# A change to a kernel

A Trainium2 kernel in raw Bass. Each change is traced through the code before it is run; then its result is given, and at the end why.

## The inputs

From the reference program:

~~~python
kernel_name = 'mk_hybrid_d2_jaxref_r8_2926e0'
~~~

The reference program's inputs, by name, type and shape:

~~~text
L0_attn_a_x: float32 [1, 2048, 128]
L0_attn_a_w_qkv: float32 [384, 128]
L0_attn_a_w_out: float32 [128, 128]
L0_attn_a_q_norm_w: float32 [8]
L0_attn_a_k_norm_w: float32 [8]
L0_attn_b_W_qk: float32 [128, 256]
L0_attn_b_b_qk: float32 [256]
L0_attn_b_W_v: float32 [128, 256]
L0_attn_b_b_v: float32 [256]
L0_attn_b_W_g: float32 [128, 256]
L0_attn_b_b_g: float32 [256]
L0_attn_b_W_o: float32 [256, 128]
L0_attn_b_b_o: float32 [128]
L0_ffn_Win: float32 [128, 64]
L0_ffn_bin_: float32 [64]
L0_ffn_W1: float32 [64, 16]
L0_ffn_b1: float32 [64, 16]
L0_ffn_W2: float32 [64, 16]
L0_ffn_b2: float32 [64]
L0_ffn_Wout: float32 [64, 128]
L0_ffn_bout: float32 [128]
L1_attn_a_W_qkv: float32 [384, 128]
L1_attn_a_W_out: float32 [128, 128]
L1_attn_b_time_decay: float32 [128]
L1_attn_b_time_first: float32 [128]
L1_attn_b_time_mix_k: float32 [1, 1, 128]
L1_attn_b_time_mix_v: float32 [1, 1, 128]
L1_attn_b_time_mix_r: float32 [1, 1, 128]
L1_attn_b_Wk: float32 [128, 128]
L1_attn_b_Wv: float32 [128, 128]
L1_attn_b_Wr: float32 [128, 128]
L1_attn_b_Wo: float32 [128, 128]
L1_ffn_ln1_w: float32 [128]
L1_ffn_ln1_b: float32 [128]
L1_ffn_ln2_w: float32 [128]
L1_ffn_ln2_b: float32 [128]
L1_ffn_conv_w: float32 [128, 1, 3]
L1_ffn_attn_w: float32 [128, 384]
L1_ffn_proj_w: float32 [128, 128]
L1_ffn_router_w: float32 [128, 4]
L1_ffn_expert_wv: float32 [4, 128, 1024]
L1_ffn_expert_proj: float32 [4, 512, 128]
~~~

## The kernel

This version passes the check below. Parts that the changes do not touch are left out, as marked.

~~~python
import numpy as np
import concourse.bass as bass
from concourse import mybir
from contextlib import ExitStack
F32 = mybir.dt.float32
BF16 = mybir.dt.bfloat16
ACT = mybir.ActivationFunctionType
ALU = mybir.AluOpType
AX = mybir.AxisListType
T, C, H = 2048, 128, 16
P = 128
NT = T // P
D = C // H
BANK = 512
QC = BANK // P
NQ = T // BANK
NEG = -1e30
PARTS = 3
KROWS = PARTS * PARTS * D
SHIFT = 2
VD = 16
M0, INNER = 64, 16
E, DFF = 4, 512
class Counter:
    def __init__(self, sem):
        self.sem, self.sent = sem, 0
    def at(self, n):
        return n + self.sent if self.sent else n
    def done(self, n):
        self.sent += n
class Kernel:
    def __init__(self, nc, ctx):
        self.nc, self.ctx, self.counters, self.count = nc, ctx, {}, 0
    def counter(self, name):
        if name not in self.counters:
            self.counters[name] = Counter(self.ctx.enter_context(self.nc.semaphore(name)))
        return self.counters[name]
    def sb(self, name, shape, dtype=F32, ctx=None):
        self.count += 1
        return (ctx or self.ctx).enter_context(self.nc.sbuf_tensor(f"{name}_{self.count}", shape, dtype))
    def ps(self, name, shape, ctx, dtype=F32):
        self.count += 1
        return ctx.enter_context(self.nc.psum_tensor(f"{name}_{self.count}", shape, dtype))
class Chain:
    def __init__(self, eng, counter):
        self.eng, self.counter, self.n = eng, counter, 0
    def __call__(self, ins):
        self.n += 1
        ins.then_inc(self.counter.sem, 1)
        self.eng.wait_ge(self.counter.sem, self.counter.at(self.n))
def bcast(ap, axis, n):
    a = ap.unsqueeze(axis)
    shape = list(a.shape)
    shape[axis] = n
    return a.broadcast_to(shape)
def load_stage(k, d, w):
    nc = k.nc
# ... lines 58 to 64 stand in the diff
            (w["raw"][:, 0:3, :], d["L0_attn_a_w_qkv"].rearrange("(b p) c -> p b c", p=P)),
            (w["raw"][:, 3, :], d["L0_attn_a_w_out"]),
            (maskf[:], d["c_mask_qk"]),
            (w["ident"][:], d["c_ident"]),
# ... lines 69 to 73 left out
        with nc.Block() as block:
            @block.sync
            def _(sp):
                with nc.allow_non_contiguous_dma(reason="per-channel vectors"):
                    for dst, src in plain:
                        sp.dma_start(dst, src).then_inc(loaded.sem, 16)
                sp.wait_ge(loaded.sem, loaded.at(16 * len(plain)))
            @block.tensor
            def _(pe):
                pe.wait_ge(loaded.sem, loaded.at(16 * len(plain)))
                for b in range(QC):
                    ins = nc.tensor.transpose(tp[:, b * P:(b + 1) * P], w["raw"][:, b, :], w["ident"][:])
                ins.then_inc(turned.sem, 1)
            @block.scalar
            def _(act):
                act.wait_ge(turned.sem, turned.at(1))
# ... lines 90 to 106 stand in the diff
    plain = [
        (w["raw"][:, 4:7, :], d["L1_attn_a_W_qkv"].rearrange("(b p) c -> p b c", p=P)),
        (w["raw"][:, 7, :], d["L1_attn_a_W_out"]),
# ... lines 110 to 142 left out
        (w["expert_wv"][:], d["L1_ffn_expert_wv"].rearrange("e c f -> c e f")),
        (w["expert_proj"][:], d["L1_ffn_expert_proj"].rearrange("e (b p) c -> p e b c", p=P)),
    ]
    for half in range(2):
        at = slice(half * M0, half * M0 + M0)
# ... lines 148 to 156 left out
def layer_norm(k, src, dst, ident, dst_t=None, affine=None, eps=1e-5):
    nc = k.nc
    with ExitStack() as ctx:
# ... lines 160 to 163 left out
        shift = k.sb("ln_shift", [P, NT], F32, ctx)
        tp = k.ps("ln_t", [P, NQ, BANK], ctx)
        step, var_ready, std_ready, scale_ready = (k.counter("ln_" + n) for n in ("step", "var", "std", "scale"))
        names = ("dve", "act")
        rows, turned, kept = ([k.counter(f"ln_{what}_{n}") for n in names] for what in ("rows", "turned", "kept"))
        half = NQ // 2
        with nc.Block() as block:
            @block.vector
            def _(dve):
# ... lines 173 to 182 left out
                nc.vector.scalar_tensor_tensor(shift[:], mv[:, :, 0], -1.0, rstd[:], ALU.mult, ALU.mult).then_inc(scale_ready.sem, 1)
                for q in range(half):
# ... lines 185 to 187 left out
                    ins.then_inc(rows[0].sem, 1)
# ... lines 189 to 197 left out
            def _(act):
# ... lines 199 to 201 left out
                for q in range(half, NQ):
                    for i in range(QC * q, QC * q + QC):
                        ins = nc.scalar.activation(dst[:, i, :], src[:, i, :], ACT.Identity, bias=shift[:, i:i + 1], scale=rstd[:, i:i + 1])
                    ins.then_inc(rows[1].sem, 1)
# ... lines 206 to 214 left out
            def _(pe):
                if dst_t is not None:
                    for n in range(half):
                        for who in range(2):
                            q = n + who * half
                            pe.wait_ge(rows[who].sem, rows[who].at(n + 1))
                            for i in range(QC):
                                ins = nc.tensor.transpose(tp[:, q, i * P:(i + 1) * P], dst[:, QC * q + i, :], ident[:])
                            ins.then_inc(turned[who].sem, 1)
# ... lines 224 to 239 left out
            def _(pe):
                for n, (src, dst, q) in enumerate(units):
                    if n >= 4:
                        pe.wait_ge(kept.sem, kept.at(n - 3))
                    for i in range(QC):
                        ins = nc.tensor.transpose(tp[:, n % 4, i * P:(i + 1) * P], src[:, QC * q + i, :], ident[:])
                    ins.then_inc(turned.sem, 1)
            @block.scalar
            def _(act):
                for n, (src, dst, q) in enumerate(units):
                    act.wait_ge(turned.sem, turned.at(n + 1))
                    nc.scalar.copy(dst[:, q * BANK:(q + 1) * BANK], tp[:, n % 4, :]).then_inc(kept.sem, 1)
# ... lines 252 to 291 left out
            def _(act):
                for n, (_, dst) in enumerate(units):
                    act.wait_ge(turned.sem, turned.at(n + 1))
                    nc.scalar.copy(dst, tp[:, n % 4, :]).then_inc(kept.sem, 1)
            @block.vector
            def _(dve):
                for i in range(NT):
                    dve.wait_ge(ready.sem, ready.at(i + 1))
                    nc.vector.tensor_tensor(x[:, i, :], out[:, i % 4, 0:C], x[:, i, :], ALU.add).then_inc(used.sem, 1)
# ... lines 301 to 304 left out
def project_stage(k, jobs, add_to=False):
    nc = k.nc
    with ExitStack() as ctx:
# ... lines 308 to 310 left out
        with nc.Block() as block:
            @block.tensor
            def _(pe):
                for n, ((chunks, dst, bias), i) in enumerate(units):
                    if n >= 8:
                        pe.wait_ge(kept.sem, kept.at(n - 7))
                    width = chunks[0][1].shape[-1]
                    for c, (x_t, wgt) in enumerate(chunks):
                        ins = nc.tensor.matmul(out[:, n % 8, 0:width], x_t[:, i * P:(i + 1) * P], wgt,
                                               start=(c == 0), stop=(c == len(chunks) - 1))
                    ins.then_inc(ready.sem, 1)
            @block.vector
            def _(dve):
                for n, ((chunks, dst, bias), i) in enumerate(units):
                    width = chunks[0][1].shape[-1]
                    dve.wait_ge(ready.sem, ready.at(n + 1))
                    o = out[:, n % 8, 0:width]
                    if add_to:
                        ins = nc.vector.tensor_tensor(dst[:, i, :], o, dst[:, i, :], ALU.add)
                    elif bias is not None:
                        ins = nc.vector.tensor_tensor(dst[:, i, :], o, bias, ALU.add)
                    else:
                        ins = nc.vector.tensor_copy(dst[:, i, :], o)
                    ins.then_inc(kept.sem, 1)
        ready.done(len(units))
        kept.done(len(units))
def qkv_stage(k, w, jobs, qkv, parts_dram, mode, loads=()):
# ... lines 338 to 341 left out
    NU = len(jobs) * QC
# ... lines 343 to 345 left out
    with ExitStack() as ctx:
# ... lines 347 to 352 left out
        loaded = k.counter("loaded")
# ... lines 354 to 362 left out
            tables = {n: (k.sb(f"cos_{n}", [P, NT, D], F32, ctx), k.sb(f"sin_{n}", [P, NT, D], F32, ctx)) for n in "qk"}
# ... lines 364 to 375 left out
            cos, sin = (t[:, tiles(c), :] for t in tables["qk"[s]])
# ... lines 377 to 382 left out
        def make_ready(eng, chain, s, c, tmp):
            if mode == "decay":
                xs = x_of(s, c).rearrange("p t (h d) -> p t h d", d=D)
                table = w["qdecay" if s == 0 else "kdecay"][:, tiles(c), :]
                last = eng.tensor_tensor(xs, xs, bcast(table, 3, D), ALU.mult)
            else:
                if c > 0:
                    eng.wait_ge(ready[s].sem, ready[s].at(c))
                last = rotate(eng, chain, s, c, tmp)
            if norm:
                chain(last)
            else:
                last.then_inc(ready[s].sem, 1)
        def normalise(eng, s, c):
            xs = x_of(s, c).rearrange("p t (h d) -> p t h d", d=D)
            eng.tensor_tensor(xs, xs, bcast(rms[:, c, :, s, :], 3, D), ALU.mult).then_inc(ready[s].sem, 1)
        with nc.Block() as block:
            @block.tensor
            def _(pe):
                def project(c):
                    for n in range(NU * c, NU * c + NU):
# ... lines 404 to 406 left out
                        width = chunks[0][1].shape[-1]
# ... lines 408 to 428 left out
            def copy_out(eng, copy, a, c):
                eng.wait_ge(turned[a].sem, turned[a].at(c + 1))
# ... lines 431 to 463 left out
            def cut_rest(eng, ops, s, c):
                if 0 <= c < NQ:
                    eng.wait_ge(rounded[0].sem, rounded[0].at(2 * c + s + 1))
                    ops.tensor_tensor(rest[:, c % 2, s], x_of(s, c), parts[:, c % 2, s, 0], ALU.subtract).then_inc(left[s].sem, 1)
            def cut_last(eng, ops, s, c):
                if 0 <= c < NQ:
                    eng.wait_ge(rounded[1].sem, rounded[1].at(2 * c + s + 1))
                    if c >= 2:
                        eng.wait_ge(turned[2].sem, turned[2].at(c - 1))
                    ops.tensor_tensor(parts[:, c % 2, s, 2], rest[:, c % 2, s], parts[:, c % 2, s, 1], ALU.subtract).then_inc(left[s].sem, 1)
            @block.vector
            def _(dve):
# ... lines 476 to 482 left out
                for n in range(NQ + 2):
# ... lines 484 to 503 left out
                    if n >= 2:
                        for a in range(PARTS):
# ... lines 506 to 526 left out
            def _(sp):
                with nc.allow_non_contiguous_dma(reason="per-channel vectors"):
                    for dst, src in loads:
                        sp.dma_start(dst, src).then_inc(loaded.sem, 16)
                for c in range(NQ):
                    for a in range(PARTS):
                        sp.wait_ge(copied[a].sem, copied[a].at(c + 1))
                    cols = slice(c * BANK, (c + 1) * BANK)
                    for s in range(2):
                        sp.dma_start(parts_dram[s][:, :, cols], turned_sb[:, s, :, cols]).then_inc(stored.sem, 16)
                sp.wait_ge(stored.sem, stored.at(16 * 2 * NQ))
                if loads:
                    sp.wait_ge(loaded.sem, loaded.at(16 * len(loads)))
        loaded.done(16 * len(loads))
# ... lines 541 to 546 left out
        for a in range(PARTS):
# ... lines 548 to 551 left out
        step_p.done(counts[1])
        if norm:
            weighted.done(1)
            for sig in (squared, ms_ready, rms_ready, inverted):
# ... lines 556 to 563 stand in the diff
    last = [max(t for t, (v, _) in enumerate(steps) if v == u) for u in range(len(UNITS))]
    stream, due = [], []
    for u, (_, j) in enumerate(UNITS):
        maxima = [("max", u, (h, s, c)) for s in range(QC) for c in range(j + 1) for h in range(HG)]
        stream += maxima[:LATE] if u else maxima
        if u:
            stream.append(("shift", u - 1, None))
# ... lines 571 to 577 stand in the diff
            for u in range(len(UNITS)):
                if t == last[u] + 3 and half == 1:
                    ring.append((t, half, "out", u, None))
            if t < 0:
# ... lines 582 to 585 left out
            while at < min(want, len(stream)) and t >= free[stream[at][1]]:
                ring.append((t, half) + stream[at])
                at += 1
    for u in range(len(UNITS)):
        if last[u] + 3 >= len(steps):
            ring.append((len(steps), 1, "out", u, None))
    assert at == len(stream)
    return steps, first, last, ring
LATE = 3
def attention_stage(k, w, v, parts_dram, scale, y):
    nc = k.nc
    STEPS, FIRST, LAST, RING = attention_plan()
    NU, NS = len(UNITS), len(STEPS)
    RBANKS, PSLOTS = 3, 6
# ... lines 600 to 607 stand in the diff
        mpart = k.sb("max_part", [P, 2, HG * QC, NQ], F32, ctx)
        mx = k.sb("row_max", [P, HG * QC], F32, ctx)
        mxb = k.sb("row_max_parts", [P, 2, SHIFT * HG * QC], BF16, ctx)
        mxt = k.sb("row_max_turned", [SHIFT * HG * QC, 2, P], BF16, ctx)
        ot = k.sb("out_turned", [P, BANK], F32, ctx)
        masked = k.sb("masked_scores", [P, 2, BANK], F32, ctx)
        rden = k.sb("inv_denominator", [P, 2, QC, HG], F32, ctx)
# ... lines 615 to 621 stand in the diff
        max_step, max_ready = k.counter("max_step"), k.counter("row_max_ready")
        scored, expd, pv_done = k.counter("scores_ready"), k.counter("probs_ready"), k.counter("pv_done")
        out_copied, cut = k.counter("pv_copied_out"), k.counter("probs_masked")
        v_cleared, v_ready, acc_cleared = k.counter("v_cleared"), k.counter("v_ready"), k.counter("acc_cleared")
        NL = PARTS * (HG + 1) * 16
        q_rows = parts_dram[0].rearrange("(h d) a t -> h a d t", d=D)
        k_rows = parts_dram[1].rearrange("(g h d) a t -> g (d a) h t", h=HG, d=D)
        OWN = [n for n, item in enumerate(RING) if item[2] == "max" and item[4][2] == UNITS[item[3]][1]]
        DIAG = [t for t, (u, kt) in enumerate(STEPS) if kt >= QC * UNITS[u][1]]
# ... lines 631 to 680 stand in the diff
                for n, t in enumerate(DIAG):
                    for hp in range(2):
                        pool.wait_ge(expd.sem, expd.at(2 * t + hp + 1))
                        tile = probs[:, (2 * t + hp) % PSLOTS, :, 0:P]
# ... lines 685 to 692 stand in the diff
                    act.wait_ge(pv_done.sem, pv_done.at(LAST[u] + 1))
                    if u >= 1:
                        at = [n for n, item in enumerate(RING) if item[2] == "out" and item[3] == u - 1][0]
                        act.wait_ge(stat_full.sem, stat_full.at(at + 1))
                    nc.scalar.copy(ot[:], acc[:]).then_inc(out_copied.sem, 1)
                for t in range(NS):
                    for hp in range(2):
                        n = 2 * t + hp
                        act.wait_ge(scored.sem, scored.at(n + 1))
                        if n >= PSLOTS:
                            act.wait_ge(pv_done.sem, pv_done.at((n - PSLOTS) // 2 + 1))
                        width = BANK - first_col(t)
                        nc.scalar.activation(probs[:, n % PSLOTS, :, 0:width], sc[hp][:, :, 0:width], ACT.Exp, scale=scale).then_inc(expd.sem, 1)
                        if hp == 0 and t - 2 in LAST:
                            copy_out(LAST.index(t - 2))
                copy_out(NU - 1)
            @block.tensor
# ... lines 710 to 720 stand in the diff
                    rows = SHIFT * HG * QC
                    nc.tensor.transpose(ring[n % RBANKS][0:rows, 0:P // 2].bitcast(BF16), mxb[:, u % 2, :], w["ident16"][:]).then_inc(stat_full.sem, 1)
                def out_unit(n, u):
                    for i in range(QC):
                        last = nc.tensor.transpose(ring[n % RBANKS][:, i * P:(i + 1) * P], ot[:, i * P:(i + 1) * P], w["ident"][:])
                    last.then_inc(stat_full.sem, 1)
                def fill_ring(t, half):
                    for n, (at, which, kind, u, arg) in enumerate(RING):
# ... lines 729 to 735 stand in the diff
                            pe.wait_ge(out_copied.sem, out_copied.at(u + 1))
                        if n >= RBANKS:
                            pe.wait_ge(stat_used.sem, stat_used.at(n + 1 - RBANKS))
                        if kind == "max":
                            max_unit(n, u, *arg)
                        elif kind == "shift":
                            shift_unit(n, u)
                        else:
# ... lines 744 to 755 stand in the diff
                    u, kt = STEPS[t]
                    g, j = UNITS[u]
                    f = first_col(t)
# ... lines 759 to 762 left out
                    for h in range(HG):
                        last = nc.tensor.matmul(acc[32 * h:32 * h + D + 1, f:BANK], v9[:, kt, g * HG + h, :], probs[:, (2 * t + h // 2) % PSLOTS, h % 2, 0:BANK - f],
                                                start=kt == 0, stop=kt == QC * j + QC - 1, tile_position=(0, 32 * h))
                    last.then_inc(pv_done.sem, 1)
                fill_ring(-1, 0)
                fill_ring(-1, 1)
                pe.wait_ge(minus_loaded.sem, minus_loaded.at(16))
                for hp in range(2):
                    scores(0, hp)
# ... lines 772 to 787 left out
            def _(dve):
                chain = Chain(dve, max_step)
                nc.vector.memset(minus[:], -1.0).then_inc(minus_ready.sem, 1)
                nc.vector.memset(acc[:], 0.0).then_inc(acc_cleared.sem, 1)
                def step(ins):
                    chain(ins)
                    dve.wait_ge(max_step.sem, max_step.at(chain.n))
                def max_unit(n, u, h, s, c):
                    j = UNITS[u][1]
                    col = h * QC + s
                    into = mpart[:, u % 2, col, c:c + 1]
                    if c == j:
                        width = (s + 1) * P
# ... lines 801 to 803 left out
                        nc.vector.tensor_tensor_reduce(masked[:, at % 2, 0:width], ring[n % RBANKS][:, 0:width], w["mask_row"][:, BANK - width:BANK], 1.0, NEG,
                                                       ALU.add, ALU.max, accum_out=into).then_inc(stat_used.sem, 1)
                    else:
                        nc.vector.reduce_max(into, ring[n % RBANKS][:], AX.X).then_inc(stat_used.sem, 1)
                    if (h, s, c) == (HG - 1, QC - 1, j):
                        dve.wait_ge(stat_used.sem, stat_used.at(n + 1))
# ... lines 810 to 823 stand in the diff
                    g, j = UNITS[u]
                    o = ring[n % RBANKS][:].rearrange("p (t h x) -> p t h x", h=HG, x=32)
                    step(nc.vector.reciprocal(rden[:, u % 2], o[:, :, :, D]))
                    dst = y[:, j * QC:(j + 1) * QC, g * HG * D:(g + 1) * HG * D].rearrange("p t (h d) -> p t h d", d=D)
                    nc.vector.tensor_tensor(dst, o[:, :, :, 0:D], bcast(rden[:, u % 2], 3, D), ALU.mult).then_inc(stat_used.sem, 1)
                for n, (_, _, kind, u, arg) in enumerate(RING):
                    dve.wait_ge(stat_full.sem, stat_full.at(n + 1))
                    if kind == "max":
                        max_unit(n, u, *arg)
                    elif kind == "shift":
                        shift_unit(n, u)
# ... lines 835 to 845 stand in the diff
        max_ready.done(NU)
        scored.done(2 * NS)
        expd.done(2 * NS)
        pv_done.done(NS)
        out_copied.done(NU)
        cut.done(2 * len(DIAG))
        for sig in (v_cleared, v_ready, acc_cleared):
            sig.done(1)
def spline_ffn_stage(k, w, xn_t, x):
    nc = k.nc
    HALF = T // 2
    with ExitStack() as ctx:
# ... lines 858 to 864 left out
        with nc.Block() as block:
            @block.tensor
            def _(pe):
# ... lines 868 to 874 left out
                for q in range(NQ):
                    half = q // 2
                    at = slice(half * M0, half * M0 + M0)
# ... lines 878 to 883 left out
            def _(act):
                for c in range(2):
                    act.wait_ge(fed.sem, fed.at(c + 1))
                    nc.scalar.activation(s2[:, c * BANK:(c + 1) * BANK], sp_in[:, c, :], ACT.Identity,
                                         bias=w["bin"][:, 0:1]).then_inc(s_ready.sem, 1)
                act.wait_ge(s_ready.sem, s_ready.at(2))
                for h in range(INNER):
                    if h >= 4:
                        act.wait_ge(summed.sem, summed.at(h - 3))
                    nc.scalar.activation(knot[:, h % 4, :], s2[:], ACT.Relu, bias=w["b1"][:, h:h + 1],
                                         scale=w["W1"][:, h:h + 1]).then_inc(knots.sem, 1)
            @block.gpsimd
            def _(pool):
                nc.gpsimd.tensor_tensor(x[:], x[:], bcast(w["bout"][:], 1, NT), ALU.add).then_inc(biased.sem, 1)
# ... lines 898 to 920 left out
def chunk_stage(k, w, kk, v, q_t, k_t, width, keep, out, inner=True):
# ... lines 922 to 926 left out
    with ExitStack() as ctx:
# ... lines 928 to 944 left out
        NS = 5 if inner else 1
        staged_k, staged_v = k.counter("tile_staged_k"), k.counter("tile_staged_v")
        with nc.Block() as block:
            @block.gpsimd
            def _(pool):
                def body(i, slot, first=False):
# ... lines 951 to 953 left out
                    if inner:
                        nc.gpsimd.tensor_copy(kts[:, slot, :], k_t[:, bass.ds(i * P, P)]).then_inc(staged.sem, 1)
                        pool.wait_ge(staged.sem, staged.at(i * NS + 1))
                        nc.gpsimd.tensor_tensor(qx[:, slot, 0:HP, :], bcast(qts[:, slot, :], 1, HP), bcast(w["headmask"][:, 0:HP], 2, P), ALU.mult).then_inc(staged.sem, 1)
                    if inner:
                        nc.gpsimd.tensor_copy(ks[:, slot, :], kk[:, bass.ds(i, 1), :]).then_inc(staged.sem, 1)
                        nc.gpsimd.tensor_copy(vs[:, slot, :, 0:width], v[:, bass.ds(i, 1), :].rearrange("p o (h e) -> p (o h) e", e=width)).then_inc(staged.sem, 1)
# ... lines 961 to 969 left out
            def _(pe):
                def scores(i, slot, first=False):
# ... lines 972 to 983 left out
                    nc.tensor.matmul(u_ps[:, 0:VW].rearrange("p (h e) -> p h e", e=width), ks[:, slot, :], vs[:, slot, :, 0:width], start=first, stop=True, skip_group_check=True).then_inc(u_ready.sem, 1)
# ... lines 985 to 993 left out
                def finish(i, slot, first_two=False):
# ... lines 995 to 998 left out
                    if inner:
                        pe.wait_ge(pv_copied.sem, pv_copied.at(i + 1))
                        rows = w["ident"][:].rearrange("p (g e) -> p g e", e=32)[:, :, 0:width]
# ... lines 1002 to 1021 left out
            def _(dve):
# ... lines 1023 to 1030 left out
                def body(i, slot, first_two=False, early=False, last=False, ahead=True):
                    par = slot % 2
                    if inner:
                        for b in range(NB):
# ... lines 1035 to 1037 left out
                            nc.vector.tensor_tensor(sm[:, par, b, :].rearrange("p (j t) -> p j t", t=P), st_ps[b][:].rearrange("p (j t) -> p j t", t=P),
                                                    bcast(w["keep_kq"][:], 1, QC), ALU.mult).then_inc(masked.sem, 1)
# ... lines 1040 to 1054 left out
            def _(act):
# ... lines 1056 to 1071 left out
                def stage_v(i, slot):
                    nc.scalar.copy(vs[:, slot, :, 0:width], v[:, bass.ds(i, 1), :].rearrange("p o (h e) -> p (o h) e", e=width)).then_inc(staged_v.sem, 1)
# ... lines 1074 to 1107 left out
def linear_features_stage(k, w, qkv, v9):
    nc = k.nc
    with ExitStack() as ctx:
        low = k.sb("elu_exp", [P, NT, 2 * C], F32, ctx)
        clipped, exped, step, v_step = k.counter("elu_clipped"), k.counter("elu_exp"), k.counter("elu_step"), k.counter("v9_step")
# ... lines 1113 to 1115 left out
        with nc.Block() as block:
            @block.vector
            def _(dve):
                chain = Chain(dve, step)
                for n in range(2):
                    nc.vector.tensor_scalar(low[:, :, n * C:(n + 1) * C], qkv[:, :, n * C:(n + 1) * C], 0.0, None, ALU.min).then_inc(clipped.sem, 1)
                for n in range(2):
                    dve.wait_ge(exped.sem, exped.at(n + 1))
                    part = qkv[:, :, n * C:(n + 1) * C]
                    chain(nc.vector.scalar_tensor_tensor(part, part, 0.0, low[:, :, n * C:(n + 1) * C], ALU.max, ALU.add))
                chain(nc.vector.tensor_scalar(qkv[:, :, 0:C], qkv[:, :, 0:C], float(D) ** -0.5, None, ALU.mult))
                counts.append(chain.n)
            @block.scalar
            def _(act):
                for n in range(2):
                    act.wait_ge(clipped.sem, clipped.at(n + 1))
                    part = low[:, :, n * C:(n + 1) * C]
                    nc.scalar.activation(part, part, ACT.Exp).then_inc(exped.sem, 1)
                act.wait_ge(v_step.sem, v_step.at(1))
                for i in range(SHARE, NT):
                    ins = nc.scalar.copy(v9[:, i, :].rearrange("p (h e) -> p h e", e=D + 1)[:, :, 0:D],
                                         qkv[:, i, 2 * C:3 * C].rearrange("p (h d) -> p h d", d=D))
                ins.then_inc(v_act.sem, 1)
            @block.gpsimd
            def _(pool):
                nc.gpsimd.memset(v9[:], 1.0).then_inc(v_step.sem, 1)
                pool.wait_ge(v_step.sem, v_step.at(1))
                for i in range(SHARE):
                    ins = nc.gpsimd.tensor_copy(v9[:, i, :].rearrange("p (h e) -> p h e", e=D + 1)[:, :, 0:D],
                                                qkv[:, i, 2 * C:3 * C].rearrange("p (h d) -> p h d", d=D))
                ins.then_inc(v_step.sem, 1)
        clipped.done(2)
        exped.done(2)
        step.done(counts[0])
        v_step.done(2)
        v_act.done(1)
def linear_divide_stage(k, num, y):
    nc = k.nc
    with ExitStack() as ctx:
        den = k.sb("linear_den", [P, NT, H], F32, ctx)
        step = k.counter("linear_divide")
        counts = []
        with nc.Block() as block:
            @block.vector
            def _(dve):
                chain = Chain(dve, step)
                n = num[:].rearrange("p t (h e) -> p t h e", e=D + 1)
                chain(nc.vector.tensor_scalar(den[:], n[:, :, :, D], 1e-6, None, ALU.max))
                chain(nc.vector.reciprocal(den[:], den[:]))
                chain(nc.vector.tensor_tensor(y.rearrange("p t (h d) -> p t h d", d=D), n[:, :, :, 0:D], bcast(den[:], 3, D), ALU.mult))
                counts.append(chain.n)
        step.done(counts[0])
def retention_heads_stage(k, w, v, parts_dram, part, diag, ret):
    nc = k.nc
    LONG = 2 * BANK
    ACTU = [(i, 0, min(i * P, LONG)) for i in range(5, NT)]
    DVEU = []
    for i in range(1, NT):
        at = 0 if i < 5 else LONG
# ... lines 1175 to 1177 left out
    ND = NT // QC
    NA, NV = len(ACTU), ND + len(DVEU)
    DRING = 3
# ... lines 1181 to 1187 stand in the diff
        twice = k.sb("twice_sum", [P, OW], F32, ctx)
        ot = k.sb("own_out_turned", [P, BANK], F32, ctx)
        a_ps = [k.ps(f"abs_act_ps{n}", [P, LONG], ctx) for n in range(2)]
        d_ps = [k.ps(f"abs_dve_ps{n}", [P, BANK], ctx) for n in range(DRING)]
        o_ps = k.ps("own_out_ps", [P, BANK], ctx)
        loaded = [k.counter(f"ret_rows_loaded{n}") for n in range(2)]
# ... lines 1194 to 1197 left out
        NL = 2 * PARTS * 16
        q_rows, k_rows = (parts_dram[s].rearrange("(h d) a t -> h a d t", d=D) for s in range(2))
# ... lines 1200 to 1205 left out
        with nc.Block() as block:
            @block.sync
            def _(sp):
                def body(h, par, first=False):
                    if not first:
                        sp.wait_ge(a_full.sem, a_full.at(h * NA - NA))
                        sp.wait_ge(d_full.sem, d_full.at(h * NV - NV))
                    for a in range(PARTS):
                        at = slice(a * PARTS * D, (a + 1) * PARTS * D)
                        sp.dma_start(qm[at, par, :], bcast(q_rows[h, a], 0, PARTS)).then_inc(loaded[par].sem, 16)
                        sp.dma_start(km[at, par, :], k_rows[h]).then_inc(loaded[par].sem, 16)
                body(0, 0, first=True)
                body(1, 1, first=True)
                with sp.Fori(1, H // 2) as n:
# ... lines 1220 to 1246 left out
            def _(pe):
# ... lines 1248 to 1265 left out
                def body(h, turn, par, first=False, second=False):
                    pe.wait_ge(loaded[par].sem, loaded[par].at(turn * NL + NL))
                    for kind, n in order:
                        if kind == "a":
# ... lines 1270 to 1272 left out
                            i, at, width = ACTU[n]
# ... lines 1274 to 1286 left out
                        else:
                            i, at, width = DVEU[n - ND]
# ... lines 1289 to 1324 left out
            def _(dve):
# ... lines 1326 to 1332 left out
                def body(h, par, first=False, first_two=False):
                    for n in range(NV):
# ... lines 1335 to 1341 left out
                        else:
                            i, at, width = DVEU[n - ND]
# ... lines 1344 to 1367 left out
def retention_norm_stage(k, w, part, diag, ret, gate, x):
    nc = k.nc
    eps = float(np.finfo(np.float32).eps)
    with ExitStack() as ctx:
# ... lines 1372 to 1374 left out
        step, squared, ms_ready, std_ready, gated, biased = (k.counter("ret_" + n) for n in ("step", "squared", "ms", "std", "gated", "biased"))
# ... lines 1376 to 1378 left out
            def _(act):
                nc.scalar.activation(sq[:], ret[:], ACT.Square).then_inc(squared.sem, 1)
                act.wait_ge(ms_ready.sem, ms_ready.at(1))
                nc.scalar.sqrt(ms[:], ms[:]).then_inc(std_ready.sem, 1)
            @block.gpsimd
            def _(pool):
                nc.gpsimd.tensor_tensor(gate[:], gate[:], ret[:], ALU.mult).then_inc(gated.sem, 1)
                nc.gpsimd.tensor_tensor(x[:], x[:], bcast(w["b_o"][:], 1, NT), ALU.add).then_inc(biased.sem, 1)
# ... lines 1387 to 1409 left out
def rwkv_stage(k, w, xn_t, out_t):
    nc = k.nc
    with ExitStack() as ctx:
# ... lines 1413 to 1422 left out
        top = xm[:, 2, :]
        wt = k.sb("decay_row", [P, T], F32, ctx)
        ps = k.ps("kvr_ps", [P, 4, BANK], ctx)
        step, mixed, fed, kept, w_ready = (k.counter("rwkv_" + n) for n in ("step", "mixed", "fed", "kept", "w"))
        args, exps = k.counter("rwkv_args"), k.counter("rwkv_exps")
        scaled, max_ready, den_ready, num_ready, add_ready, over = (k.counter("rwkv_" + n) for n in ("scaled", "max", "den", "num", "add", "over"))
# ... lines 1429 to 1447 left out
                chain(nc.vector.scalar_tensor_tensor(wt[:], kk, w["first"][:, 0:1], pmax[:, 0:T], ALU.add, ALU.max))
                dve.wait_ge(kept.sem, kept.at(2 * NQ))
                nc.vector.tensor_tensor(e1, pmax[:, 0:T], wt[:], ALU.subtract).then_inc(args.sem, 1)
                nc.vector.scalar_tensor_tensor(e2, kk, w["first"][:, 0:1], wt[:], ALU.add, ALU.subtract).then_inc(args.sem, 1)
# ... lines 1452 to 1467 left out
            def _(pool):
                pool.wait_ge(max_ready.sem, max_ready.at(1))
                nc.gpsimd.tensor_tensor(add[:], kk, pmax[:, 1:], ALU.subtract).then_inc(add_ready.sem, 1)
                pool.wait_ge(exps.sem, exps.at(4))
                pool.wait_ge(num_ready.sem, num_ready.at(1))
                nc.gpsimd.tensor_tensor(top, e1, num[:, 0:T], ALU.mult).then_inc(over.sem, 1)
                nc.gpsimd.tensor_tensor(vv, e2, vv, ALU.mult).then_inc(over.sem, 1)
                pool.wait_ge(over.sem, over.at(2))
                nc.gpsimd.tensor_tensor(top, top, vv, ALU.add).then_inc(over.sem, 1)
            @block.tensor
            def _(pe):
                for n in range(3):
                    pe.wait_ge(mixed.sem, mixed.at(n + 1))
                    for q in range(NQ):
                        u = n * NQ + q
                        if u >= 4:
                            pe.wait_ge(kept.sem, kept.at(u - 3))
                        nc.tensor.matmul(ps[:, u % 4, :], w["wT"][:, 8 + n, :], xm[:, n, q * BANK:(q + 1) * BANK],
                                         start=True, stop=True).then_inc(fed.sem, 1)
# ... lines 1487 to 1517 left out
        for sig in (max_ready, den_ready, num_ready, add_ready):
            sig.done(1)
        exps.done(4)
def conv_stage(k, w, h_t, hc_t):
    nc = k.nc
    step = k.counter("conv_step")
# ... lines 1524 to 1526 left out
        def _(dve):
            chain = Chain(dve, step)
            chain(nc.vector.tensor_scalar(hc_t[:], h_t[:], w["conv_w"][:, 2:3], None, ALU.mult))
            for tap in (1, 0):
                lag = 2 - tap
                chain(nc.vector.scalar_tensor_tensor(hc_t[:, lag:], h_t[:, 0:T - lag], w["conv_w"][:, tap:tap + 1], hc_t[:, lag:], ALU.mult, ALU.add))
            counts.append(chain.n)
    step.done(counts[0])
def experts_stage(k, w, h_t, y, x):
    nc = k.nc
    NF = DFF // P
    with ExitStack() as ctx:
# ... lines 1539 to 1541 left out
        free = k.sb("not_picked", [P, NT], F32, ctx)
# ... lines 1543 to 1548 left out
        routed, step, added = k.counter("routed"), k.counter("route_step"), k.counter("moe_added")
        upped, gated, hid_ready, downed, out_used = (k.counter("expert_" + n) for n in ("up", "gate", "hidden", "down", "used"))
        counts = []
        with nc.Block() as block:
            @block.tensor
            def _(pe):
# ... lines 1555 to 1570 left out
                        nc.tensor.matmul(gp[g % 2][:], w["expert_wv"][:, e, f * P:(f + 1) * P], rhs, start=True, stop=True).then_inc(upped.sem, 1)
                        nc.tensor.matmul(vp[g % 2][:], w["expert_wv"][:, e, DFF + f * P:DFF + (f + 1) * P], rhs, start=True, stop=True).then_inc(upped.sem, 1)
# ... lines 1573 to 1579 left out
                pe.wait_ge(out_used.sem, out_used.at(NQ * E * QC - 2 * QC))
                down(NQ, -1)
            @block.gpsimd
            def _(pool):
                nc.gpsimd.tensor_tensor(x[:], x[:], y[:], ALU.add).then_inc(added.sem, 1)
            @block.scalar
            def _(act):
                def body(n, first=False):
                    for g in range(E * NF):
                        act.wait_ge(upped.sem, upped.at(n * (2 * E * NF) + (2 * g + 1)))
                        if not first or g >= 4:
                            act.wait_ge(hid_ready.sem, hid_ready.at(n * (E * NF) + (g - 3)))
                        nc.scalar.activation(gate[:, g % 4, :], gp[g % 2][:], ACT.Silu).then_inc(gated.sem, 1)
                body(0, first=True)
                with act.Fori(1, NQ) as n:
                    body(n)
            @block.vector
            def _(dve):
# ... lines 1598 to 1608 left out
                def add_out(n, e):
                    dve.wait_ge(downed.sem, downed.at(n * E + (e + 1)))
                    for s in range(QC):
                        i = n * QC + s - (QC if e < 0 else 0)
                        if e != 0:
                            dve.wait_ge(out_used.sem, out_used.at(n * (E * QC) + ((e - 1) * QC + s + 1)))
# ... lines 1615 to 1617 left out
                def body(n, first=False):
                    for e in range(E):
                        for f in range(NF):
                            g = e * NF + f
                            dve.wait_ge(gated.sem, gated.at(n * (E * NF) + (g + 1)))
                            dve.wait_ge(upped.sem, upped.at(n * (2 * E * NF) + (2 * g + 2)))
                            if f == 0 and (not first or e >= 2):
                                dve.wait_ge(downed.sem, downed.at(n * E + (e - 1)))
# ... lines 1626 to 1641 left out
def store_stage(k, x, out):
    nc = k.nc
    stored = k.counter("stored")
    with nc.Block() as block:
        @block.sync
        def _(sp):
            sp.dma_start(out.rearrange("o (t p) c -> p (o t) c", p=P), x[:]).then_inc(stored.sem, 16)
            sp.wait_ge(stored.sem, stored.at(16))
# ... lines 1650 to 1727 left out
def build(nc, d, out):
    ctx = ExitStack()
    with ctx:
        k = Kernel(nc, ctx)
        w = {name: k.sb(name, shape, dtype) for name, shape, dtype in [
# ... lines 1733 to 1738 left out
            ("w_o_r", [P, 2, C], F32), ("b_o", [P, C], F32),
            ("Win", [P, M0], F32), ("bin", [P, 1], F32), ("W1", [P, INNER], F32), ("b1", [P, INNER], F32),
            ("W2", [P, INNER], F32), ("b2", [P, 1], F32), ("Wout", [P, C], F32), ("bout", [P, C], F32),
# ... lines 1742 to 1749 stand in the diff
            w["raw"] = k.sb("raw_weights", [P, 12, C], F32, inner)
            qkv = k.sb("qkv", [P, NT, 3 * C], F32, inner)
            with ExitStack() as first:
# ... lines 1753 to 1808 left out
~~~

## The check

Each version is built for the chip and then run in the instruction-level simulator with its race detector on. The run must end, and the outputs must be finite and agree with the reference within bounds. A version can fail by a data race, a semaphore race, a deadlock, NaN or inf, wrong values, a read of memory that it has not written, or a refusal by the build. The simulator fills memory that was never written with NaN and refuses most reads of bytes that still belong to an earlier tile. The race detector takes semaphore waits and drains, with what follows from them, as order. Queue order serves between TensorE's matmuls and transposes, except in the row-tile case below; on another engine it does not order a compute instruction's write after an earlier compute instruction's read, whatever the distance. It also counts as data races, when nothing orders them, two engines on one PSUM bank and 32-partition quadrant, reads included; two matmuls from different row tiles of one tiling mode into one bank and quadrant; and two Pool instructions in which different Q7 cores both read or both write the same 16 partitions, the cores being counted from each operand's start partition. A wait on an engine's compute instruction covers its earlier compute instructions. Most reads of SBUF or PSUM bytes last written under another tensor's name are refused, padding included.

## Change 1, to the kernel above

~~~diff
--- before.py
+++ after.py
@@ -58,7 +58,6 @@
     with ExitStack() as ctx:
         maskf = k.sb("mask_f32", [P, P], F32, ctx)
         tp = k.ps("weight_t", [P, BANK], ctx)
-        padded = [k.counter(f"rows_padded_{n}") for n in "qk"]
         loaded, turned, kept = k.counter("loaded"), k.counter("weights_turned"), k.counter("weights_kept")
         plain = [
             (w["X"][:], d["x"].rearrange("o (t p) c -> p (o t) c", p=P)),
@@ -90,17 +89,11 @@
                 nc.scalar.copy(w["wT"][:, 0:QC, :].rearrange("p a b -> p (a b)"), tp[:]).then_inc(kept.sem, 1)
             @block.vector
             def _(dve):
-                nc.vector.memset(w["q_max"][64:P, :, :], 0.0).then_inc(padded[0].sem, 1)
                 dve.wait_ge(loaded.sem, loaded.at(16 * len(plain)))
                 nc.vector.memset(w["mask_row"][:, 0:BANK - P], 0.0).then_inc(kept.sem, 1)
                 nc.vector.tensor_copy(w["mask_row"][:, BANK - P:BANK], maskf[:]).then_inc(kept.sem, 1)
                 nc.vector.tensor_copy(w["ident16"][:], w["ident"][:]).then_inc(kept.sem, 1)
-            @block.gpsimd
-            def _(pool):
-                nc.gpsimd.memset(w["k_max"][64:P, :, :], -1.0).then_inc(padded[1].sem, 1)
         loaded.done(16 * len(plain))
-        for sig in padded:
-            sig.done(1)
         turned.done(1)
         kept.done(4)
 def rest_loads(d, w):
@@ -556,8 +549,9 @@
                 sig.done(NQ)
 HG = 4
 NG = H // HG
-BUFS = 3
-UNITS = [(0, 0), (0, 1), (0, 2), (0, 3), (1, 3), (2, 3), (3, 3), (1, 2), (2, 2), (3, 2), (1, 1), (1, 0), (2, 1), (2, 0), (3, 1), (3, 0)]
+GBUFS = 2
+UNITS = [(g, j if g % 2 == 0 else NQ - 1 - j) for g in range(NG) for j in range(NQ)]
+LOAD_STEPS = 10
 def attention_plan():
     steps = [(u, kt) for u, (_, j) in enumerate(UNITS) for kt in range(QC * (j + 1))]
     first = [min(t for t, (v, _) in enumerate(steps) if v == u) for u in range(len(UNITS))]
@@ -571,7 +565,8 @@
             stream += maxima[LATE:]
         due.append((len(stream) + LATE + 1, max(1, first[u] - 3) if u else 0))
     stream.append(("shift", len(UNITS) - 1, None))
-    free = [min(first[u - BUFS + 1] + 3, first[u - 1] - 2) if u >= BUFS else -1 for u in range(len(UNITS))]
+    ends = [last[(g + 1) * NQ - 1] for g in range(NG)]
+    free = [ends[g - GBUFS] + LOAD_STEPS if g >= GBUFS else -1 for g, _ in UNITS]
     ring, at = [], 0
     for t in range(-1, len(steps)):
         for half in range(2):
@@ -600,8 +595,8 @@
     ROWS = KROWS + SHIFT
     counts = []
     with ExitStack() as ctx:
-        uq = k.sb("unit_q", [P, BUFS, HG, BANK], BF16, ctx)
-        uk = k.sb("unit_k", [P, BUFS, HG, T], BF16, ctx)
+        uq = k.sb("group_q", [P, GBUFS, HG, T], BF16, ctx)
+        uk = k.sb("group_k", [P, GBUFS, HG, T], BF16, ctx)
         minus = k.sb("minus_one", [SHIFT, BANK], BF16, ctx)
         probs = k.sb("probs", [P, PSLOTS, 2, BANK], F32, ctx)
         v9 = k.sb("v_ones", [P, NT, H, D + 1], F32, ctx)
@@ -615,7 +610,7 @@
         ring = [k.ps(f"stat{n}", [P, BANK], ctx) for n in range(RBANKS)]
         sc = [k.ps(f"score{n}", [P, 2, BANK], ctx) for n in range(2)]
         acc = k.ps("pv", [P, BANK], ctx)
-        loaded = [k.counter(f"unit_loaded{b}") for b in range(BUFS)]
+        loaded, begun = [k.counter(f"group_loaded{b}") for b in range(GBUFS)], k.counter("first_block_loaded")
         minus_ready, minus_loaded = k.counter("minus_ready"), k.counter("minus_loaded")
         shift_in = k.counter("shift_rows_loaded")
         stat_full, stat_used = k.counter("stat_bank_full"), k.counter("stat_bank_used")
@@ -631,50 +626,49 @@
         def first_col(t):
             u, kt = STEPS[t]
             return max(0, kt - QC * UNITS[u][1]) * P
-        def loads_of(u):
-            return NL * (u // BUFS + 1)
-        def load_k(eng, u):
-            g, j = UNITS[u]
-            keys = BANK * (j + 1)
+        def loads_of(g):
+            return NL * (g // GBUFS + 1)
+        def load_k(eng, g, cols, sig):
             for a in range(PARTS):
                 at = slice(a * PARTS * D, (a + 1) * PARTS * D)
-                eng.dma_start(uk[at, u % BUFS, :, 0:keys], k_rows[g][:, :, 0:keys]).then_inc(loaded[u % BUFS].sem, 16)
-        def load_q(eng, u):
-            g, j = UNITS[u]
-            for a in range(PARTS):
-                at = slice(a * PARTS * D, (a + 1) * PARTS * D)
-                for h in range(HG):
-                    rows = bcast(q_rows[g * HG + h, a][:, j * BANK:(j + 1) * BANK], 1, PARTS)
-                    eng.dma_start(uq[at, u % BUFS, h, :], rows).then_inc(loaded[u % BUFS].sem, 16)
+                eng.dma_start(uk[at, g % GBUFS, :, cols], k_rows[g][:, :, cols]).then_inc(sig.sem, 16)
+        def load_q(eng, g, heads, cols, sig):
+            for h in heads:
+                for a in range(PARTS):
+                    at = slice(a * PARTS * D, (a + 1) * PARTS * D)
+                    eng.dma_start(uq[at, g % GBUFS, h, cols], bcast(q_rows[g * HG + h, a][:, cols], 1, PARTS)).then_inc(sig.sem, 16)
+        FIRST_COLS, OTHER_COLS, ALL_COLS = slice(0, BANK), slice(BANK, T), slice(0, T)
         with nc.Block() as block:
             @block.sync
             def _(sp):
-                def load(u):
-                    if u >= BUFS:
-                        sp.wait_ge(scored.sem, scored.at(2 * LAST[u - BUFS] + 2))
-                    load_k(sp, u)
-                    if u >= BUFS - 1:
-                        load_q(sp, u)
+                def load_group(g):
+                    if g >= GBUFS:
+                        sp.wait_ge(scored.sem, scored.at(2 * LAST[(g - GBUFS + 1) * NQ - 1] + 2))
+                    load_k(sp, g, ALL_COLS, loaded[g % GBUFS])
+                    load_q(sp, g, range(HG), ALL_COLS, loaded[g % GBUFS])
                 def load_shift(u):
                     at = [n for n, item in enumerate(RING) if item[2] == "shift" and item[3] == u][0]
+                    g, j = UNITS[u]
                     sp.wait_ge(stat_used.sem, stat_used.at(at + 1))
-                    nt = HG * QC
-                    for n in range(SHIFT):
-                        r = KROWS + n
-                        sp.dma_start(uq[r:r + 1, u % BUFS, :, :].rearrange("o h (i q) -> o (h i) q", q=P),
-                                     mxt[n * nt:(n + 1) * nt, u % 2, :]).then_inc(shift_in.sem, 16)
-                load(0)
+                    for h in range(HG):
+                        rows = uq[KROWS:ROWS, g % GBUFS, h, j * BANK:(j + 1) * BANK].rearrange("n (i q) -> n i q", q=P)
+                        sp.dma_start(rows, mxt[h * SHIFT * QC:(h + 1) * SHIFT * QC, u % 2, :]).then_inc(shift_in.sem, 16)
+                load_k(sp, 0, FIRST_COLS, begun)
+                load_q(sp, 0, range(HG // 2), FIRST_COLS, begun)
                 sp.wait_ge(minus_ready.sem, minus_ready.at(1))
                 ones = uk[KROWS:ROWS].rearrange("r b h t -> r (b h t)").rearrange("r (c t) -> r c t", t=BANK)
-                sp.dma_start(ones, bcast(minus[:], 1, BUFS * HG * NQ)).then_inc(minus_loaded.sem, 16)
-                load(1)
-                load(2)
+                sp.dma_start(ones, bcast(minus[:], 1, GBUFS * HG * NQ)).then_inc(minus_loaded.sem, 16)
+                load_k(sp, 0, OTHER_COLS, loaded[0])
+                load_q(sp, 0, range(HG // 2), OTHER_COLS, loaded[0])
                 load_shift(0)
-                for u in range(NU):
-                    if u + 1 < NU:
-                        load_shift(u + 1)
-                    if u + BUFS < NU:
-                        load(u + BUFS)
+                load_group(1)
+                todo = [(item[0], 1, item[3]) for item in RING if item[2] == "shift" and item[3] > 0]
+                todo += [(LAST[(g - GBUFS + 1) * NQ - 1] + 1, 0, g) for g in range(GBUFS, NG)]
+                for _, is_shift, what in sorted(todo):
+                    if is_shift:
+                        load_shift(what)
+                    else:
+                        load_group(what)
             @block.gpsimd
             def _(pool):
                 nc.gpsimd.memset(v9[:], 1.0).then_inc(v_cleared.sem, 1)
@@ -685,8 +679,8 @@
                         nc.gpsimd.affine_select(tile, tile, [[0, 2], [1, P]], ALU.is_ge, 0.0, base=0, channel_multiplier=-1).then_inc(cut.sem, 1)
             @block.scalar
             def _(act):
-                for u in range(BUFS - 1):
-                    load_q(act, u)
+                load_q(act, 0, range(HG // 2, HG), FIRST_COLS, begun)
+                load_q(act, 0, range(HG // 2, HG), OTHER_COLS, loaded[0])
                 act.wait_ge(v_cleared.sem, v_cleared.at(1))
                 nc.scalar.copy(v9[:, :, :, 0:D], v[:, :, 2 * C:3 * C].rearrange("p t (h d) -> p t h d", d=D)).then_inc(v_ready.sem, 1)
                 def copy_out(u):
@@ -710,11 +704,11 @@
             def _(pe):
                 def max_unit(n, u, h, s, c):
                     g, j = UNITS[u]
-                    b = u % BUFS
+                    b, at = g % GBUFS, j * BANK + s * P
                     own = c == j
                     width = (s + 1) * P if own else BANK
                     out = ring[n % RBANKS]
-                    last = nc.tensor.matmul(out[:, 0:width], uq[0:KROWS, b, h, s * P:(s + 1) * P], uk[0:KROWS, b, h, c * BANK:c * BANK + width],
+                    last = nc.tensor.matmul(out[:, 0:width], uq[0:KROWS, b, h, at:at + P], uk[0:KROWS, b, h, c * BANK:c * BANK + width],
                                             start=True, stop=True)
                     last.then_inc(stat_full.sem, 1)
                 def shift_unit(n, u):
@@ -729,7 +723,11 @@
                         if (at, which) != (t, half):
                             continue
                         if kind == "max" and arg == (0, 0, 0):
-                            pe.wait_ge(loaded[u % BUFS].sem, loaded[u % BUFS].at(loads_of(u)))
+                            g = UNITS[u][0]
+                            if u == 0:
+                                pe.wait_ge(begun.sem, begun.at(NL))
+                            else:
+                                pe.wait_ge(loaded[g % GBUFS].sem, loaded[g % GBUFS].at(loads_of(g)))
                         elif kind == "shift":
                             pe.wait_ge(max_ready.sem, max_ready.at(u + 1))
                         elif kind == "out":
@@ -744,12 +742,13 @@
                             out_unit(n, u)
                 def scores(t, hp):
                     u, kt = STEPS[t]
-                    b, f = u % BUFS, first_col(t)
+                    g, j = UNITS[u]
+                    b, f = g % GBUFS, first_col(t)
                     if hp == 0 and t == FIRST[u]:
-                        pe.wait_ge(shift_in.sem, shift_in.at(SHIFT * 16 * (u + 1)))
+                        pe.wait_ge(shift_in.sem, shift_in.at(HG * 16 * (u + 1)))
                     for i in range(2):
                         h = 2 * hp + i
-                        last = nc.tensor.matmul(sc[hp][:, i, 0:BANK - f], uk[0:ROWS, b, h, kt * P:(kt + 1) * P], uq[0:ROWS, b, h, f:BANK],
+                        last = nc.tensor.matmul(sc[hp][:, i, 0:BANK - f], uk[0:ROWS, b, h, kt * P:(kt + 1) * P], uq[0:ROWS, b, h, j * BANK + f:(j + 1) * BANK],
                                                 start=True, stop=True)
                     last.then_inc(scored.sem, 1)
                 def pv(t):
@@ -810,14 +809,14 @@
                         row_max(u)
                 def row_max(u):
                     j = UNITS[u][1]
-                    nt = HG * QC
-                    high, low = mxb[:, u % 2, 0:nt], mxb[:, u % 2, nt:2 * nt]
+                    high, low = (mxb[:, u % 2, :].rearrange("p (h n i) -> p n h i", n=SHIFT, i=QC)[:, n] for n in range(SHIFT))
+                    top = mx[:].rearrange("p (h i) -> p h i", i=QC)
                     step(nc.vector.tensor_reduce(mx[:], mpart[:, u % 2, :, 0:j + 1], AX.X, ALU.max))
-                    step(nc.vector.tensor_copy(high, mx[:]))
-                    nc.vector.tensor_tensor(low, mx[:], high, ALU.subtract).then_inc(max_ready.sem, 1)
+                    step(nc.vector.tensor_copy(high, top))
+                    nc.vector.tensor_tensor(low, top, high, ALU.subtract).then_inc(max_ready.sem, 1)
                 def shift_unit(n, u):
                     if u >= 2:
-                        dve.wait_ge(shift_in.sem, shift_in.at(SHIFT * 16 * (u - 1)))
+                        dve.wait_ge(shift_in.sem, shift_in.at(HG * 16 * (u - 1)))
                     rows = mxt.shape[0]
                     nc.vector.tensor_copy(mxt[:, u % 2, :], ring[n % RBANKS][0:rows, 0:P // 2].bitcast(BF16)).then_inc(stat_used.sem, 1)
                 def out_unit(n, u):
@@ -835,11 +834,12 @@
                     else:
                         out_unit(n, u)
                 counts.append(chain.n)
-        for b in range(BUFS):
-            loaded[b].done(NL * len([u for u in range(NU) if u % BUFS == b]))
+        begun.done(NL)
+        for b in range(GBUFS):
+            loaded[b].done(NL * NG // GBUFS)
         minus_ready.done(1)
         minus_loaded.done(16)
-        shift_in.done(SHIFT * 16 * NU)
+        shift_in.done(HG * 16 * NU)
         stat_full.done(len(RING))
         stat_used.done(len(RING))
         max_step.done(counts[0])
@@ -1181,7 +1181,7 @@
     assert NV % DRING == 0
     OW = 32
     with ExitStack() as ctx:
-        qm, km = w["q_max"], w["k_max"]
+        qm, km = (k.sb(f"head_{n}", [KROWS, 2, T], BF16, ctx) for n in "qk")
         sm = k.sb("own_scores", [P, 2, T], F32, ctx)
         sa = k.sb("own_positive", [P, 2, T], F32, ctx)
         vh = k.sb("ret_v_head", [P, 2, NT, OW], F32, ctx)
@@ -1742,8 +1742,7 @@
             ("mix", [P, 3], F32), ("decay", [P, 1], F32), ("first", [P, 1], F32),
             ("ln1_w", [P, 1], F32), ("ln1_b", [P, 1], F32), ("ln2_w", [P, 1], F32), ("ln2_b", [P, 1], F32),
             ("conv_w", [P, 3], F32), ("attn_w", [P, 3 * C], F32), ("proj_w", [P, C], F32), ("router", [P, E], F32),
-            ("expert_wv", [P, E, 2 * DFF], F32), ("expert_proj", [P, E, DFF // P, C], F32),
-            ("q_max", [P, 2, T], BF16), ("k_max", [P, 2, T], BF16)]}
+            ("expert_wv", [P, E, 2 * DFF], F32), ("expert_proj", [P, E, DFF // P, C], F32)]}
         parts_dram = [nc.dram_tensor(f"{n}_parts", (C, PARTS, T), BF16, kind="Internal").ap() for n in "qk"]
         x = w["X"]
         with ExitStack() as inner:
~~~

### Trace

**1. The hunks in order.**
- `load_stage`: both pad memsets and the `padded` counters go.
- Plan: `GBUFS = 2`, new `UNITS`, `LOAD_STEPS = 10`, `free` from `ends`.
- Tiles: `group_q` and `group_k`, each [P, 2, 4, 2048] BF16.
- Counters: `loaded[0..1]`, new `begun`; `shift_in` counts 64 per unit.
- SP and ACT: loads per group; shift loads per head; SP order from `todo`.
- PE: `begun` or `loaded` waits, and new column offsets in uq.
- DVE: `mxb` becomes (h n i); `shift_in` wait retuned.
- `retention_heads_stage`: `qm`, `km` are local [KROWS, 2, T]; `q_max`, `k_max` leave `w`.

**2. Removed memsets.** They wrote rows 64 to 127 of `q_max` and `k_max`. No wait on `padded` is printed. `kept` still gets 1 from ACT and 3 from DVE, matching `kept.done(4)`.

**3. Retention rows.** KROWS = 3·3·8 = 72. The DMAs write `at` = 0:24, 24:48, 48:72 of both slots, so the new tiles are filled completely. The matmul operands are in left-out lines. They are unchanged, so a whole-tile slice now means 72 rows; the dropped rows contributed 0·(-1) = 0. An explicit bound of 128 cannot be seen or excluded.

**4. Space.** Attention had 12288 + 49152 bytes plus 16384 for the two permanent tiles, 77824 in all; it now has 32768 + 32768 = 65536. Retention gains 16384 and loses 16384. No stage grows.

**5. Load counts.** NL = 3·5·16 = 240. `begun`: SP gives 3 K DMAs and 2·3 Q DMAs, ACT gives 2·3, so 15·16 = 240. `loaded[0]` for group 0 gets the same 15. Group 1 has 3 + 12 = 15 on `loaded[1]`. Group 2 brings `loaded[0]` to 480, and `NL * NG // GBUFS` = 480. Each target counts all DMAs then issued, so the rule that only the full increment means landed is kept.

**6. Can group 2 satisfy the wait for 240 on `loaded[0]`?** Lengths are 4, 8, 12, 16 | 16, 12, 8, 4 | 4, 8, 12, 16 | 16, 12, 8, 4. LAST[3] = 39, LAST[7] = 79. `load_group(2)` waits for `scored` ≥ 80. PE met `loaded[0]` ≥ 240 at u = 1, long before that score. Group 3 similarly waits for 160, behind PE's wait on `loaded[1]`.

**7. Overwrite of a slot.** Group 2 writes rows 0:72 of slot 0. Its readers are group 0's max units and scores, none of them after scores(39, 1) on PE. The wait on 80 covers them. Group 3 has the same cover at step 79.

**8. First block.** Unit 0 has j = 0: max units read columns 0:512 of K and Q; scores read kt 0..3, the same K columns. `begun` covers them for all four heads. The OTHER loads touch 512:2048, disjoint. Unit 1's first max waits for 240 on `loaded[0]`, and groups load all of T.

**9. Rows 72 and 73.** `ones` is [2, 2·4·2048] = [2, 16384], split [2, 32, 512]; the broadcast count is 2·4·4 = 32. PE waits on `minus_loaded` before scores(0, 0). Later K loads stop at row 72, so the ones survive. Uq rows 72:74 come only from `load_shift`, for exactly the block that scores read at `j * BANK + f`.

**10. Shift layout.** `mxb` column = h·8 + n·4 + i; both `high` and `low` are [P, 4, 4], as is `top`. After the transpose, `mxt` partition h·8 + n·4 + i holds that vector. The DMA source is partitions 8h..8h+7 by 128; the destination is [2, 4, 128], ordered n, i, q. Both hold 1024 elements in the same order. Is the unequal shape legal? The Q loads of the passing version join a [24, 512] side with an [8, 3, 512] one, so shapes are matched by flattened order. Destination partitions step through dim 0 only, as the Trainium skill's DMA rules require. High and low reach rows 72 and 73, each times -1.

**11. `shift_in`.** Four DMAs per unit give 64. PE waits 64(u+1) at FIRST[u]; DVE waits 64(u-1) before reusing `mxt[:, u % 2]`. Could unit u-1's increments fill that for u-2? Due times put shift u at about FIRST[u]-3; the shortest unit has 4 steps, so for u = 8 it is t = 77, past FIRST[7] = 76. Then PE has already waited for units up to 7 before emitting shift 8, and SP follows through `stat_used`. For u = 1 it is t = 1, after scores(0). The `want` pacing lines are left out; their targets are printed in `due`.

**12. Shift rows reused.** Unit 8 writes block (slot 0, j 0), last read by unit 0. Its `load_shift` is behind `load_group(2)` on SP, so the wait of 80 orders it. Unit 12 comes behind `load_group(3)`.

**13. Plan.** free[8] = 39 + 10 = 49; the first three maxima of unit 8 are due with shift 7, at 73. free[12] = 79 + 10 = 89; unit 12's first maxima are due at 104 - 3 = 101. Neither bound delays a due item, so `assert at == len(stream)` is not threatened.

**14. Cycle on SP?** At t = -1 PE emits 16 maxima, 3 of unit 1, then shift 0. Those three need OTHER loads, which SP issues before `load_shift(0)` and ACT issues before any wait. `todo` puts `load_group(2)` at 40, after shift 4 (due 37), and `load_group(3)` at 80, after shift 8 (due 77). Scores(39) needs only shift 3, scores(79) only shift 7. Shift 9 (due 81) follows and is needed at step 84. No cycle appears.

**15. Adjacent units of 4 steps, 7 and 8.** This adjacency is new. Out 7 is in the ring at 82. `copy_out(8)` runs in ACT step 85, waiting for out 7 and pv_done 84. Out 8 is at 86, after it. PE issues ring time 82 without needing ACT step 85, so this closes too. Row maxima of unit 8 write `mxb` slot 0, whose reader, shift 6, was at 65.

**16. `mx` reuse.** The `low` instruction reads `mx` without a chained wait. The next reduction is preceded by `dve.wait_ge(stat_used.sem, stat_used.at(n + 1))`, whose later increment covers it.

**17. Weighing.** No printed line gives a fault. The riskiest new access is the group reload over slot 0, closed by the `scored.at(2 * LAST[...] + 2)` wait; next is the reordered shift DMA, closed by the (h n i) layout. What remains is the unseen retention operands and any unseen use of removed names. The forecast is a pass.

Verdict before the run: it passes the check (chance of passing: 86 in 100).

### Result

The version failed with a semaphore race.

~~~text
SemaphoreRace: DVE (I-6234) waits for semaphore $140 shift_rows_loaded >= 448, which can be met by SP (I-811) (incremented it to 400), SP (I-812) (incremented it to 416), SP (I-813) (incremented it to 432), SP (I-814) (incremented it to 448) and also by SP (I-816) (incremented it to 464), SP (I-817) (incremented it to 480), SP (I-818) (incremented it to 496), SP (I-819) (incremented it to 512): on hardware the wait may pass after either.
~~~

## Trying a fix

The DVE wait is `shift_unit(8)`: 64·7 = 448. Unit 6 raises `shift_in` to 400–448, unit 7 to 464–512. `load_shift(7)` waits only for shift 7's `stat_used`, ahead of DVE's wait, and DVE there counted units only up to 5. Unit 7 follows unit 6's landing only if PE passes scores(68, 0) before shift 7. Step 11 took 73, a deadline, as shift 7's time; left-out pacing likely placed it earlier. The old `free` held unit 8 to min(68 + 3, 76 - 2) = 71; the new one gives 39 + 10 = 49. PE's wait at `FIRST[u]` has the same weakness. A repair must separate two units in flight. One counter per `mxt` slot does so at any pacing and keeps the group plan.

~~~diff
--- before.py
+++ after.py
@@ -613,5 +613,5 @@
         loaded, begun = [k.counter(f"group_loaded{b}") for b in range(GBUFS)], k.counter("first_block_loaded")
         minus_ready, minus_loaded = k.counter("minus_ready"), k.counter("minus_loaded")
-        shift_in = k.counter("shift_rows_loaded")
+        shift_in = [k.counter(f"shift_rows_loaded{b}") for b in range(2)]
         stat_full, stat_used = k.counter("stat_bank_full"), k.counter("stat_bank_used")
         max_step, max_ready = k.counter("max_step"), k.counter("row_max_ready")
@@ -653,5 +653,5 @@
                     for h in range(HG):
                         rows = uq[KROWS:ROWS, g % GBUFS, h, j * BANK:(j + 1) * BANK].rearrange("n (i q) -> n i q", q=P)
-                        sp.dma_start(rows, mxt[h * SHIFT * QC:(h + 1) * SHIFT * QC, u % 2, :]).then_inc(shift_in.sem, 16)
+                        sp.dma_start(rows, mxt[h * SHIFT * QC:(h + 1) * SHIFT * QC, u % 2, :]).then_inc(shift_in[u % 2].sem, 16)
                 load_k(sp, 0, FIRST_COLS, begun)
                 load_q(sp, 0, range(HG // 2), FIRST_COLS, begun)
@@ -746,5 +746,5 @@
                     b, f = g % GBUFS, first_col(t)
                     if hp == 0 and t == FIRST[u]:
-                        pe.wait_ge(shift_in.sem, shift_in.at(HG * 16 * (u + 1)))
+                        pe.wait_ge(shift_in[u % 2].sem, shift_in[u % 2].at(HG * 16 * (u // 2 + 1)))
                     for i in range(2):
                         h = 2 * hp + i
@@ -817,5 +817,5 @@
                 def shift_unit(n, u):
                     if u >= 2:
-                        dve.wait_ge(shift_in.sem, shift_in.at(HG * 16 * (u - 1)))
+                        dve.wait_ge(shift_in[u % 2].sem, shift_in[u % 2].at(HG * 16 * (u // 2)))
                     rows = mxt.shape[0]
                     nc.vector.tensor_copy(mxt[:, u % 2, :], ring[n % RBANKS][0:rows, 0:P // 2].bitcast(BF16)).then_inc(stat_used.sem, 1)
@@ -840,5 +840,6 @@
         minus_ready.done(1)
         minus_loaded.done(16)
-        shift_in.done(HG * 16 * NU)
+        for sig in shift_in:
+            sig.done(HG * 16 * NU // 2)
         stat_full.done(len(RING))
         stat_used.done(len(RING))
~~~

Unit u+2's DMAs follow `stat_used` of shift u+2, which DVE issues only after the full count of unit u on the same counter, so both waits are unambiguous. Each counter ends at 64·8 = 512. Change 1 dropped more counters than it added, so one more stays within the old number. Shifts 8 and 12 still come after 49 and 89, behind their group loads. The remaining risk is a later fault, such as the unseen retention operands. Chance of passing: 87 in 100.

The patched version passed the check.

The patched version passed in the simulator and was not run on a chip. It cures the fault by separating units in flight, at the price of one more counter; the group loads, shift layout and run-ahead stay. PE's split wait had no failing run of its own. The cause's "= 71" puts the new unit order into the old `free`; in the passing kernel it was min(72 + 3, 88 - 2) = 75. The pacing lines are left out, so the exact ring time of shift 7 is not shown; that PE issues it ahead of `scores(68, 0)` follows from the report, since behind that wait unit 7's increments would be ordered after those that the DVE wait counts.

## Why change 1 failed

An increment that a wait does not count, but that could meet it in place of one it counts, must be ordered after that wait or after the increments it counts. The dropped `min(first[u - BUFS + 1] + 3, first[u - 1] - 2)` gave the second from unit 3 on, since shift u follows three maxima of unit u+1. A chip is likely exposed too: the Trainium skill's DMA page warns that a later DMA on a shared semaphore can satisfy a wait before the earlier one has landed.

The trace in hindsight. Step 11 asked the right question and closed it falsely: "Due times put shift u at about FIRST[u]-3". `due` is a deadline; the printed lower bound is `t >= free[stream[at][1]]`. Step 13 computed that bound for unit 8, yet used it only to show that nothing is delayed. Comparing old and new `free` shows the risk before the run: from unit 3 on, the old one kept the next shift at least two steps behind `FIRST` of the unit before it, while the new one is constant over a group and for shift 7 allows 49 against 68.

The shift times in step 14 (37, 77, 81) and the 65 in step 15 are deadlines as well, so only upper bounds. The out times 82 and 86 in step 15 are exact, from the printed `last[u] + 3`. Step 16 holds, and so does the count of 64 per unit in step 11. Step 17's "No printed line gives a fault" is wrong, and it ranked the group reload above the shared counter.

To carry over. When a change relaxes the earliest time at which scheduled work may issue, recheck each cumulative DMA semaphore shared by successive transfers against the earliest bound, not the deadline: something must order the next transfer's increments behind the wait for the previous one, or behind the increments which that wait counts.
